# A change to a kernel

A Trainium2 kernel in raw Bass. Each change is traced through the code before it is run; then its result is given, and at the end why.

## The kernel

This version passes the check below. Parts that the changes do not touch are left out, as marked.

~~~python
from contextlib import ExitStack
import numpy as np
import concourse.bass as bass
from concourse import mybir
F32 = mybir.dt.float32
F32R = mybir.dt.float32r
I32 = mybir.dt.int32
U32 = mybir.dt.uint32
ALU = mybir.AluOpType
ACT = mybir.ActivationFunctionType
AX = mybir.AxisListType.X
NB, N, D = 8, 512, 256
TT = N // 128
NT = NB * TT
NU = NB * 8
E, HID = 8, 256
# ... lines 17 to 23 left out
EPS = float(np.finfo(np.float32).eps)
# ... lines 25 to 36 left out
def program(nc, T):
    ctx = ExitStack()
    def sem(name):
        return ctx.enter_context(nc.semaphore(name))
    def dram(name, shape):
        return nc.dram_tensor(name, shape, F32).ap()
    with ctx:
        def sb(name, shape, dt=F32, c=ctx):
            return c.enter_context(nc.sbuf_tensor(name, shape, dt))
# ... lines 46 to 56 left out
            return rows.rearrange("(p t) d -> p t d", p=128)
# ... lines 58 to 64 stand in the diff
        stage = sb("stage", [128, 2, 512])
        WO = sb("WO", [128, 8, D])
        bh = sb("bh", [128, 48], F32R)
        bl = sb("bl", [128, 48], F32R)
        w1 = sb("w1", [128, NT])
        w2 = sb("w2", [128, NT])
# ... lines 71 to 104 left out
        d_cst, v_mh, d_gw = sem("d_cst"), sem("v_mh"), sem("d_gw")
        d_wo = sem("d_wo")
        d_w1s, p_w1, d_w1o, d_w, d_w2 = (sem(n) for n in ("d_w1s", "p_w1", "d_w1o", "d_w", "d_w2"))
        r_ms, r_rk, r_op, r_sl, r_c = (sem(n) for n in ("r_ms", "r_rk", "r_op", "r_sl", "r_c"))
        d_sc, d_z, r_cn, r_tab, r_et, r_sel = (sem(n) for n in ("d_sc", "d_z", "r_cn", "r_tab", "r_et", "r_sel"))
        d_id, r_val, r_st, r_ls = (sem(n) for n in ("d_id", "r_val", "r_st", "r_ls"))
        d_g, f_x = [sem(f"d_g{i}") for i in range(4)], sem("f_x")
        a_whi, v_wlo = sem("a_whi"), sem("v_wlo")
        d_st = [sem(f"d_st{i}") for i in range(8)]
        d_b0, a_bh, v_bl, d_b1 = sem("d_b0"), sem("a_bh"), sem("v_bl"), sem("d_b1")
        class Phase:
            def __init__(self, s, nx):
                self.m_x, self.m_qk, self.m_v, self.m_s = (sem(n + s) for n in ("m_x", "m_qk", "m_v", "m_s"))
                self.m_t, self.m_o, self.m_y = (sem(n + s) for n in ("m_t", "m_o", "m_y"))
                self.m_h, self.m_lg = sem("m_h" + s), sem("m_lg" + s)
# ... lines 120 to 130 stand in the diff
                self.d_x = [sem(f"d_x{i}{s}") for i in range(nx)]
                self.d_h, self.d_r = sem("d_h" + s), sem("d_r" + s)
# ... lines 133 to 319 left out
        def places(e, ph, k, piece):
# ... lines 321 to 328 left out
            elif piece == 2:
                e.scalar_tensor_tensor(pl[:, 1, 0:n], v, 0.0, cst[:, C_PAD + off:C_PAD + off + n], ALU.is_equal,
                                       ALU.mult).then_inc(r_st, 1)
            elif piece == 3:
                e.tensor_scalar(w, v, -1.0, 0.0, ALU.add, ALU.max).then_inc(r_st, 1)
# ... lines 334 to 336 left out
            else:
                e.scalar_tensor_tensor(place[:, off:off + n], v, -1.0, pl[:, 1, 0:n], ALU.add, ALU.add).then_inc(r_ls, 1)
        def attention_a():
            c = ExitStack()
            def b(name, shape, dt=F32):
# ... lines 342 to 348 stand in the diff
                Wl = b("Wl", [128, 2, 3072], F32R)
# ... lines 350 to 361 left out
                X = b("X", [128, 3, TT, D])
                xn = b("xn", [128, TT, D])
                mn, rs, rc = (b(n, [128, 3, 4]) for n in ("mn", "rs", "rc"))
                sts, mvs, ves, rstds, hh, ss, r2, lg, v8, i8, if8, dv = gate_buffers(b)
# ... lines 366 to 379 left out
                def tensor(e):
# ... lines 381 to 494 left out
                    def outproj(bt, half):
# ... lines 496 to 509 left out
                        for t2 in range(2):
                            t = half * 2 + t2
                            for ch in range(8):
                                i = e.matmul(bank[7][:, t2 * 256:t2 * 256 + 256], OT[:, ch, t * 128:(t + 1) * 128],
# ... lines 514 to 520 stand in the diff
                            if bt < NB - 1:
                                e.wait_ge(v_v, 8 * bt + 15)
                        else:
                            e.wait_ge(q.a_hT, 2 * bt + 1)
                        turn4(hh, kc, q.m_h)
# ... lines 526 to 532 stand in the diff
                                             gw[:, kc], start=kc == 0, stop=kc == 1)
# ... lines 534 to 592 left out
                def scalar(e):
# ... lines 594 to 616 left out
                    def exps(h):
# ... lines 618 to 621 left out
                        for t in range(TT):
                            ps = P[:, pb, OFF[t]:OFF[t] + (t + 1) * 128]
                            i = e.activation(ps, ps, ACT.Exp, bias=mn[:, pb, t:t + 1], scale=-1.0,
                                             accum_out=rs[:, pb, t:t + 1])
# ... lines 626 to 634 left out
                    def heads(u):
                        e.wait_ge(q.m_o, u + 1)
                        if u == 0:
                            e.wait_ge(v_wlo, 12)
# ... lines 639 to 652 stand in the diff
                            e.wait_ge(q.m_lg, bt)
                        if kc == 0 and bt == 0:
                            e.wait_ge(d_w1o, 32 * E)
                        e.copy(hT[:, kc], bank[7][:]).then_inc(q.a_hT, 1)
                    def ratio(bt):
                        e.wait_ge(q.v_top, 11 * bt + 10)
                        e.activation(dv[:], dv[:], ACT.Exp).then_inc(q.a_ev, 1)
# ... lines 660 to 673 left out
                    e.copy(bh[:], stage[:, 0, 0:48]).then_inc(a_bh, 1)
                    high(2, 0)
                    for u in range(NU):
                        bt, p = divmod(u, 8)
                        nx = bt + 1 < NB
                        for hl in range(2):
                            h = 2 * u + hl
                            copy_p(h, 0)
                            copy_p(h, 1)
# ... lines 683 to 690 stand in the diff
                                high(u + 2 + hl, 1 - hl)
                            if p == 1 and nx:
                                x_high(bt + 1, hl)
                            if p == 3 and bt and hl:
                                gate_high(bt - 1, 0)
# ... lines 696 to 702 stand in the diff
                        cs = slice(cn * 512, (cn + 1) * 512)
# ... lines 704 to 706 left out
                    def stats(w, bt, t):
                        if t == 0 and w == 0:
                            e.wait_ge(q.d_x[bt % 3], 16 * (bt // 3) + 16)
                        elif t == 0:
                            e.wait_ge(q.v_x1, 2 * bt + 2)
                        e.bn_stats(sts[:, w, t], X[:, bt % 3, t]).then_inc(q.v_st[w], 1)
                    def gather_stats(w, bt):
# ... lines 714 to 717 left out
                    def normal(w, bt, t):
                        if t == 0:
                            e.wait_ge(q.p_rs[w], 2 * bt + 2)
                            if w == 0 and bt > 2:
                                e.wait_ge(q.d_r, 16 * bt - 32)
                            elif w:
                                e.wait_ge(q.m_x, turned(min(bt + 1, NB - 1), 1))
                                if bt > NB - 3:
# ... lines 726 to 742 stand in the diff
                                        ALU.subtract).then_inc(q.v_xT, 1)
# ... lines 744 to 771 left out
                    def residual(bt, half):
                        k = bt % 3
                        e.wait_ge(q.m_y, 2 * bt + half + 1)
                        e.wait_ge(p_xb, 4 * bt + 4)
                        xh = X[:, k, 2 * half:2 * half + 2]
# ... lines 777 to 782 stand in the diff
                        if bt:
                            if at in (15, 16, 17, 18):
                                stats(1, bt - 1, at - 15)
                            elif at == 19:
# ... lines 787 to 794 stand in the diff
                                top_two(e, q, 1, bt - 1, lg, v8, i8, if8, dv)
                            elif at == 50:
                                top_two(e, q, 2, bt - 1, lg, v8, i8, if8, dv)
# ... lines 798 to 845 left out
                    e.tensor_tensor(bl[:], stage[:, 0, 0:48], bh[:].bitcast(F32), ALU.subtract).then_inc(v_bl, 1)
                    e.memset(ones[:], 1.0)
# ... lines 848 to 853 stand in the diff
                        for hl in range(2):
# ... lines 855 to 868 left out
                            if p == 1 and nx:
# ... lines 870 to 895 stand in the diff
                    def copy_k(u):
                        bt, p = divmod(u - 2, 8)
                        if u == 0:
                            e.wait_ge(p_xb, 4)
                            e.wait_ge(p_qs, 4)
# ... lines 901 to 913 stand in the diff
                            e.wait_ge(d_sc, 128 * bt - 128)
# ... lines 915 to 926 left out
                    def scale(h):
                        e.wait_ge(q.v_rc, h + 1)
                        e.wait_ge(p_kd, 2 * min((h + 4) // 2, NU))
                        for t in range(TT):
                            w = (t + 1) * 128
                            ps = P[:, h % 3, OFF[t]:OFF[t] + w]
# ... lines 933 to 944 stand in the diff
                    e.wait_ge(d_cst, 32)
                    e.wait_ge(v_mh, 1)
                    deviation(0, 0)
                    scale_q(0)
# ... lines 949 to 955 stand in the diff
                    for u in range(NU):
                        bt, p = divmod(u, 8)
                        scale(2 * u + 1)
# ... lines 959 to 963 left out
                        else:
                            scale(2 * u + 2)
                        if p == 3 and bt:
# ... lines 967 to 978 stand in the diff
                            for n in range(4):
# ... lines 980 to 983 left out
# ... lines 984 to 990 stand in the diff
                    e.dma_start(cst[:], T["c_cst"]).then_inc(d_cst, 16)
                    e.dma_start(bout[:], T["b_out"].partition_broadcast(128)).then_inc(d_cst, 16)
                    e.dma_start(X[:, 0], T["x"][0].rearrange("(t p) d -> p t d", p=128)).then_inc(q.d_x[0], 16)
                    for n in range(12):
# ... lines 995 to 1001 stand in the diff
                        if n >= 8:
                            e.wait_ge(v_wlo, n - 7)
                        e.dma_start(OT[:, n % 8], T["qkv"][0][:, kc, cn * 512:(cn + 1) * 512]).then_inc(d_st[n % 8], 16)
                    e.dma_start(stage[:, 0, 0:48], T["mlp_b"]).then_inc(d_b0, 16)
# ... lines 1006 to 1009 left out
                    e.wait_ge(v_z, 1)
# ... lines 1011 to 1013 left out
                    for bt in range(NB):
# ... lines 1015 to 1022 left out
                        if bt == 0:
                            e.wait_ge(d_b1, 32)
                            for i, k in enumerate(W1_ORDER):
# ... lines 1026 to 1030 left out
                                e.dma_start(w1lD[:, k], stage[:].rearrange("p a b -> p (a b)")).then_inc(d_w1o, 16)
# ... lines 1032 to 1035 left out
        def attention_b(experts_finals, q_a):
            c = ExitStack()
            def b(name, shape, dt=F32):
                return sb(f"{name}_1", shape, dt, c)
# ... lines 1040 to 1045 stand in the diff
                tab = b("tab", [128, 3, 512])
                xn = b("xn", [128, TT, D])
# ... lines 1048 to 1052 left out
                yg = b("yg", [128, 4, 2, D])
                V = b("V", [128, 2, TT, 512])
                PT = b("PT", [128, 2, WIDE])
                xl = b("xl", [128, TT, D])
# ... lines 1057 to 1060 left out
                X = b("X", [128, 3, TT, D])
                OT = b("OT", [128, 8, 512])
                sts, mvs, ves, rstds, hh, ss, r2, lg, v8, i8, if8, dv = gate_buffers(b)
# ... lines 1064 to 1072 left out
                def tensor(e):
# ... lines 1074 to 1175 left out
                    def outproj(bt, half):
# ... lines 1177 to 1188 left out
                        for t2 in range(2):
                            t = half * 2 + t2
                            for ch in range(8):
                                i = e.matmul(bank[7][:, t2 * 256:t2 * 256 + 256], OT[:, ch, t * 128:(t + 1) * 128],
# ... lines 1193 to 1199 stand in the diff
                            e.wait_ge(q.a_hT, 2 * bt + 1)
                        turn4(hh, kc, q.m_h)
                    def gate_logits(bt):
                        e.wait_ge(q.a_hT, 2 * bt + 2)
# ... lines 1204 to 1263 left out
                def scalar(e):
# ... lines 1265 to 1281 left out
                    def exps(u, half):
# ... lines 1283 to 1287 left out
                        for t in (2 * half, 2 * half + 1):
                            ps = P[:, pb, OFF[t]:OFF[t] + (t + 1) * 128]
                            i = e.activation(ps, ps, ACT.Exp, bias=mn[:, pb, t:t + 1], scale=-1.0,
                                             accum_out=rs[:, pb, t:t + 1])
                        if half:
                            i.then_inc(q.a_exp, 1)
                    def scale(u):
# ... lines 1295 to 1307 left out
                    def heads(u):
                        e.wait_ge(q.m_o, u + 1)
# ... lines 1310 to 1328 stand in the diff
                    experts_over(e)
# ... lines 1330 to 1338 left out
                    for u in range(NU):
# ... lines 1340 to 1362 left out
                        if u + 1 < NU:
                            scale(u + 1)
# ... lines 1365 to 1379 stand in the diff
                        g, x = bt * TT + t, X[:, bt % 3, t]
                        if n == 0:
                            e.wait_ge(q.d_x[bt % 3], 16 * (bt // 3) + 16)
                            e.wait_ge(d_yg, 32 * bt + 32)
                        if j:
                            e.wait_ge(v_cb, 8 * bt + n)
                        e.scalar_tensor_tensor(x, yg[:, t, j], (w1, w2)[j][:, g:g + 1], x, ALU.mult,
# ... lines 1387 to 1393 stand in the diff
                    def gather_stats(w, bt):
# ... lines 1395 to 1398 left out
                    def normal(w, bt, t):
                        if t == 0:
                            e.wait_ge(q.p_rs[w], 2 * bt + 2)
                            if w == 0 and bt:
                                e.wait_ge(q.m_x, turned(bt - 1, 1))
                            elif w and bt:
# ... lines 1405 to 1419 stand in the diff
                                        ALU.subtract).then_inc(q.v_xT, 1)
# ... lines 1421 to 1443 left out
                    def residual(bt, half):
# ... lines 1445 to 1449 left out
                    def between(u, s):
                        bt, p = divmod(u, 8)
                        at = 7 * p + s
                        if bt:
                            if at in (5, 6):
                                stats(1, bt - 1, 2 * (at - 5))
                                stats(1, bt - 1, 2 * (at - 5) + 1)
                            elif at == 7:
                                gather_stats(1, bt - 1)
# ... lines 1459 to 1467 stand in the diff
                                route(e, q, 1, bt - 1, 0)
# ... lines 1469 to 1472 left out
                        if bt == NB - 1:
                            if at in AT_LIST:
                                listing(e, 1, 0, AT_LIST.index(at))
# ... lines 1476 to 1484 stand in the diff
                        if bt and bt + 1 < NB and at in (2, 3):
                            normal(0, bt + 1, 2 * (at - 2))
# ... lines 1487 to 1514 left out
                    for u in range(NU):
# ... lines 1516 to 1537 left out
                        if p == 0 and bt:
                            residual(bt - 1, 1)
                        between(u, 5)
# ... lines 1541 to 1547 stand in the diff
                        e.tensor_scalar(ves[:, w], mvs[:, w, :, 1], 1e-5, None, ALU.add).then_inc(q.p_rs[w], 1)
# ... lines 1549 to 1561 stand in the diff
                            e.wait_ge(q.a_q, 2 * (u - 1) + j + 1)
                            e.wait_ge(p_lo, 2 * (u - 1) + j + 1)
                        e.tensor_tensor(rf[:, j], rp[:, j, 0], rp[:, j, 1], ALU.add).then_inc(p_rf, 1)
# ... lines 1565 to 1578 left out
                    for u in range(NU):
# ... lines 1580 to 1588 left out
                        if p == 2 and bt == 0:
# ... lines 1590 to 1600 stand in the diff
                            for a in range(4):
# ... lines 1602 to 1605 left out
                        if p == 0 and bt > 1:
                            for n in range(4, 8):
# ... lines 1608 to 1615 stand in the diff
                    if bt > 2:
                        e.wait_ge(q.p_xs, bt - 2)
# ... lines 1618 to 1624 stand in the diff
                    e.wait_ge(q_a.m_y, 2 * NB)
# ... lines 1626 to 1631 left out
                    e.dma_start(tab[:], T["tab"][1]).then_inc(d_tab, 16)
                    fetch(e, 1)
                    fetch(e, 2)
                    for bt in range(1, NB):
                        if bt == NB - 1:
                            fetch_ids(e, 1, 0)
                        store(bt - 1)
                        if bt + 2 < NB:
                            fetch(e, bt + 2)
                            fetch_x(e, bt + 2)
                    return store
            return (tensor, scalar, vector, gpsimd, sync), q
        d_br, v_bz = sem("d_br"), sem("v_bz")
        d_y = [sem(f"d_y{i}") for i in range(2)]
        a_fx, v_fx, f_up, v_gl, a_sg, v_ac = (
            sem(n) for n in ("a_fx", "v_fx", "f_up", "v_gl", "a_sg", "v_ac"))
        f_a, a_at, f_dn, a_y = (sem(n) for n in ("f_a", "a_at", "f_dn", "a_y"))
        d_end, a_fin, v_fin, d_xr = (sem(n) for n in ("d_end", "a_fin", "v_fin", "d_xr"))
        def experts(ph, q):
# ... lines 1651 to 1653 left out
            BL = NB - 1
            def b(name, shape, dt=F32):
                return sb(f"{name}f_{ph}", shape, dt, c)
            with c:
# ... lines 1658 to 1691 left out
                def tensor(e, late):
# ... lines 1693 to 1754 left out
                    for a in range(NS):
# ... lines 1756 to 1769 left out
                        elif a == 14:
                            e.wait_ge(q.v_lg, NB)
# ... lines 1772 to 1774 left out
                            tally(e, ph, 1)
# ... lines 1776 to 1782 stand in the diff
                        e.wait_ge(f_x, T0 + a + 1)
# ... lines 1784 to 1786 left out
                    def gate(a):
# ... lines 1788 to 1790 left out
                        e.activation(sg[:, a % 2], gl[:, a % 2], ACT.Sigmoid, scale=ALPHA).then_inc(a_sg, 1)
# ... lines 1792 to 1817 left out
                    for a in range(NS):
# ... lines 1819 to 1823 left out
                        if a + 2 < NS:
# ... lines 1825 to 1831 stand in the diff
                            gate_high(BL, 1)
                        elif a == 12:
                            ratio(BL)
                    if last:
                        for bt in range(NB):
                            for t in range(TT):
                                g = bt * TT + t
                                if t == 0:
                                    e.wait_ge(d_st[bt], STAGED[bt] + 32)
# ... lines 1841 to 1847 stand in the diff
                        e.wait_ge(a_fx, T0 + a + 1)
                        e.tensor_tensor(XTl[:, k], src, XTh[:, k].bitcast(F32), ALU.subtract).then_inc(v_fx, 1)
                    def act(a):
# ... lines 1851 to 1856 left out
                        e.scalar_tensor_tensor(li[:, k], li[:, k], 1.0, gl[:, k], ALU.add, ALU.mult).then_inc(v_gl, 1)
# ... lines 1858 to 1868 left out
                    def behind(a):
                        if a == 0:
                            residual(BL, 1)
                        elif a == 1:
                            for t in range(TT):
                                stats(1, BL, t)
                            gather_stats(1, BL)
# ... lines 1876 to 1884 stand in the diff
                            route(e, q, ph, BL, 0)
# ... lines 1886 to 1927 left out
                def gpsimd(e, late):
                    deviation, mean_square, residual = late
# ... lines 1930 to 1936 left out
                    for a in range(NS):
                        if a + 6 < NS:
                            gather(e, ph, q, a + 6)
                        if a < 8:
                            put_ids(e, ph, BL - 1, a)
                        elif 16 <= a < 24:
# ... lines 1943 to 1951 stand in the diff
                    for k in range(2):
                        e.wait_ge(d_y[k], 16 * (ph + 1) * ((NS + 1 - k) // 2))
                def sync(e, store):
                    def flat(w):
                        return w.bitcast(F32).rearrange("p x k n -> p x (k n)")
                    if not last:
                        e.dma_start(flat(W1l[:]), w1lD).then_inc(d_w, 16)
                        e.dma_start(flat(W1h[:, W1_STAY:E]), w1hD[:, W1_STAY:E]).then_inc(d_w, 16)
                        e.dma_start(W2[:], T["w2"]).then_inc(d_w2, 16)
# ... lines 1961 to 2021 left out
        def _(e):
            late = first[1](e)
            second[1](e, late)
            late = third[1](e)
            fourth[1](e, late)
        @block.vector
        def _(e):
            late = first[2](e)
            second[2](e, late)
            late = third[2](e)
            fourth[2](e, late)
        @block.gpsimd
        def _(e):
            late = first[3](e)
            second[3](e, late)
            late = third[3](e)
            fourth[3](e, late)
        @block.sync
        def _(e):
            late = first[4](e)
            second[4](e, late)
            late = third[4](e)
# ... lines 2044 to 2075 left out
def kernel(**inputs):
# ... lines 2077 to 2084 left out
    arrays = dict(constants())
    arrays["x"] = g["attn_a_x"]
    arrays["qkv0"] = rows(g["attn_a_w_qkv"])
    arrays["qkv1"] = rows(_np.concatenate([g[f"attn_b_w_a{n}"].reshape(D, 1024) for n in "qkv"], axis=1))
    arrays["wo0"] = rows(g["attn_a_w_out"])
    arrays["wo1"] = rows(g["attn_b_w_ao"].reshape(1024, D))
    arrays["b_out"] = g["attn_a_b_out"]
    arrays["norm_w"] = g["ffn_norm_w"]
    arrays["gate_wT"] = rows(_np.ascontiguousarray(g["ffn_gate_w"].T))
    arrays["gate_b"] = g["ffn_gate_b"]
    m1 = g["ffn_mlp1_w"].reshape(E, HID, 2, D).transpose(0, 2, 1, 3).reshape(E, 2 * HID, 2, 128)
    arrays["w1"] = _np.ascontiguousarray(m1.transpose(3, 0, 2, 1).reshape(128, E, 4 * HID))
    m2 = g["ffn_mlp2_w"].reshape(E, D, 2, 128)
# ... lines 2098 to 2113 left out
~~~

## The check

Each version is built for the chip and then run in the instruction-level simulator with its race detector on. The run must end, and the outputs must be finite and agree with the reference within bounds. A version can fail by a data race, a semaphore race, a deadlock, NaN or inf, wrong values, a read of memory that it has not written, or a refusal by the build. The simulator fills memory that was never written with NaN and refuses most reads of bytes that still belong to an earlier tile.

## Change 1, to the kernel above

~~~diff
--- before.py
+++ after.py
@@ -58,7 +58,7 @@
         cst = sb("cst", [128, C_N])
         ident = cst[:, C_ID:C_ID + 128]
         bout = sb("bout", [128, D])
-        nw = sb("nw", [128, D])
+        nw = sb("nw", [128, 2])
         gw = sb("gw", [128, 2, E])
         gb = sb("gb", [128, E])
         mhalf = sb("mhalf", [128, TT])
@@ -120,11 +120,11 @@
                 self.a_xT, self.a_q, self.a_exp, self.a_pt = (sem(n + s) for n in ("a_xT", "a_q", "a_exp", "a_pt"))
                 self.a_o = sem("a_o" + s)
                 self.n_p = sem("n_p" + s)
-                self.a_ss, self.a_hT, self.a_ev = (sem(n + s) for n in ("a_ss", "a_hT", "a_ev"))
+                self.a_h, self.a_hT, self.a_ev = (sem(n + s) for n in ("a_h", "a_hT", "a_ev"))
                 self.v_xT, self.v_mx, self.v_rc = (sem(n + s) for n in ("v_xT", "v_mx", "v_rc"))
                 self.v_x1 = sem("v_x1" + s)
                 self.v_st = [sem("v_st0" + s), sem("v_st1" + s)]
-                self.v_xn, self.v_xl, self.v_h, self.v_lg = (sem(n + s) for n in ("v_xn", "v_xl", "v_h", "v_lg"))
+                self.v_xn, self.v_xl, self.v_lg = (sem(n + s) for n in ("v_xn", "v_xl", "v_lg"))
                 self.v_top, self.v_w = sem("v_top" + s), sem("v_w" + s)
                 self.p_rs = [sem("p_rs0" + s), sem("p_rs1" + s)]
                 self.p_r2, self.p_xs = sem("p_r2" + s), sem("p_xs" + s)
@@ -342,7 +342,7 @@
                 return sb(f"{name}_0", shape, dt, c)
             q = Phase("", 3)
             v_q, v_v, p_kd, p_xb, v_kz = (sem(n) for n in ("v_q", "v_v", "p_kd", "p_xb", "v_kz"))
-            v_z = sem("v_z")
+            v_z, v_gw, v_w1 = sem("v_z"), sem("v_gw"), sem("v_w1")
             d_tab, p_qs = sem("d_tab"), sem("p_qs")
             with c:
                 Wh = b("Wh", [128, 2, 3072], F32R)
@@ -514,7 +514,7 @@
                                              WO[:, ch], start=ch == 0, stop=ch == 7)
                         i.then_inc(q.m_y, 1)
                     def gate_turn(bt, kc):
-                        e.wait_ge(q.v_h, bt + 1)
+                        e.wait_ge(q.a_h, bt + 1)
                         if kc == 0:
                             e.wait_ge(q.v_x1, 2 * bt + 2)
                             e.wait_ge(q.v_xT, turned(min(bt + 2, NB - 1), 1))
@@ -526,7 +526,7 @@
                     def gate_logits(bt):
                         e.wait_ge(q.a_hT, 2 * bt + 2)
                         if bt == 0:
-                            e.wait_ge(d_gw, 48)
+                            e.wait_ge(v_gw, 1)
                         for t in range(TT):
                             for kc in range(2):
                                 i = e.matmul(bank[7][:, t * E:(t + 1) * E], hT[:, kc, t * 128:(t + 1) * 128],
@@ -639,14 +639,15 @@
                         if u > 7:
                             e.wait_ge(q.m_y, 2 * (u // 8))
                         e.copy(OT[:, u % 8], bank[6][:]).then_inc(q.a_o, 1)
-                    def squares(bt):
+                    def gate_in(bt):
                         e.wait_ge(q.v_xl, 4 * bt + 4)
+                        e.wait_ge(q.p_r2, 5 * bt + 5)
                         if bt:
                             e.wait_ge(q.d_h, 16 * bt)
                             e.wait_ge(q.m_h, 2 * bt)
                         for t in range(TT):
-                            i = e.activation(hh[:, t], xn[:, t], ACT.Square, accum_out=ss[:, t:t + 1])
-                        i.then_inc(q.a_ss, 1)
+                            i = e.activation(hh[:, t], xn[:, t], ACT.Copy, scale=r2[:, t:t + 1])
+                        i.then_inc(q.a_h, 1)
                     def gate_high(bt, kc):
                         e.wait_ge(q.m_h, 2 * bt + kc + 1)
                         if kc == 0 and bt:
@@ -683,8 +684,8 @@
                             if p == 5 and hl == 0 and bt:
                                 ratio(bt - 1)
                             copy_p(h, 2)
-                            if p == 2 and hl and bt:
-                                squares(bt - 1)
+                            if p == 3 and hl == 0 and bt:
+                                gate_in(bt - 1)
                             if h + 2 < 2 * NU:
                                 exps(h + 2)
                             if u + 2 + hl < NU:
@@ -696,7 +697,7 @@
                             if p == 4 and bt and hl == 0:
                                 gate_high(bt - 1, 1)
                         heads(u)
-                    return squares, gate_high, ratio
+                    return gate_in, gate_high, ratio
                 def vector(e):
                     def split(n):
                         cn, kc = SPLIT[n]
@@ -726,17 +727,6 @@
                                     e.wait_ge(q.d_r, 16 * bt)
                         e.tensor_scalar(xn[:, t], X[:, bt % 3, t], mvs[:, w, t, 0:1], rstds[:, w, t:t + 1],
                                         ALU.subtract, ALU.mult).then_inc((q.v_xn, q.v_xl)[w], 1)
-                    def gate_in(bt, t):
-                        if t == 0:
-                            e.wait_ge(q.p_r2, 2 * bt + 2)
-                            if bt == 0:
-                                e.wait_ge(d_gw, 48)
-                            else:
-                                e.wait_ge(q.d_h, 16 * bt)
-                                e.wait_ge(q.m_h, 2 * bt)
-                        i = e.scalar_tensor_tensor(hh[:, t], xn[:, t], r2[:, t:t + 1], nw[:], ALU.mult, ALU.mult)
-                        if t == TT - 1:
-                            i.then_inc(q.v_h, 1)
                     def x_low(bt, kc):
                         e.wait_ge(q.a_xT, turned(bt, kc))
                         e.tensor_tensor(xTl[:, bt % 2, kc], bank[7][:], xTh[:, bt % 2, kc].bitcast(F32),
@@ -777,6 +767,14 @@
                         e.tensor_tensor(xh, bank[7][:].rearrange("p (t d) -> p t d", t=2), xh,
                                         ALU.add).then_inc(q.v_x1, 1)
                     AT_LIST = (15, 16, 17, 22, 23, 24, 25, 26, 27, 28, 33, 34, 35, 36, 37, 38)
+                    def gate_norm():
+                        e.wait_ge(d_gw, 48)
+                        e.tensor_tensor(gw[:], gw[:], nw[:].rearrange("p (k a) -> p k a", a=1).broadcast_to([128, 2, E]),
+                                        ALU.mult).then_inc(v_gw, 1)
+                    def norm_w1(i):
+                        e.wait_ge(d_w1s, 16 * i + 16)
+                        for kc in range(2):
+                            e.tensor_scalar(stage[:, kc], stage[:, kc], nw[:, kc:kc + 1], None, ALU.mult).then_inc(v_w1, 1)
                     def between(u, s):
                         bt, p = divmod(u, 8)
                         at = 10 * p + s
@@ -787,8 +785,6 @@
                                 gather_stats(1, bt - 1)
                             elif at in (22, 23, 24, 25):
                                 normal(1, bt - 1, at - 22)
-                            elif at in (31, 32, 33, 34):
-                                gate_in(bt - 1, at - 31)
                             elif at == 48:
                                 top_two(e, q, 0, bt - 1, lg, v8, i8, if8, dv)
                             elif at == 49:
@@ -848,6 +844,7 @@
                     e.memset(Sz[:], 0.0)
                     e.memset(tk[:], 0.0)
                     invert(0)
+                    gate_norm()
                     for u in range(NU):
                         bt, p = divmod(u, 8)
                         nx = bt + 1 < NB
@@ -870,26 +867,28 @@
                                 x_low(bt + 1, hl)
                             if p == 0 and bt:
                                 residual(bt - 1, hl)
+                        if bt == 0:
+                            norm_w1(p)
                         between(u, 8)
                         between(u, 9)
-                    return residual, stats, gather_stats, normal, gate_in, (lg, v8, i8, if8, dv)
+                    return residual, stats, gather_stats, normal, (lg, v8, i8, if8, dv)
                 def gpsimd(e):
                     def deviation(w, bt):
                         e.wait_ge(q.v_st[w], 5 * bt + 5)
                         e.tensor_scalar(ves[:, w], mvs[:, w, :, 1], 1e-5, None, ALU.add).then_inc(q.p_rs[w], 1)
                         e.wait_ge(q.p_rs[w], 2 * bt + 1)
                         e.tensor_tensor(rstds[:, w], ves[:, w], mhalf[:], ALU.pow).then_inc(q.p_rs[w], 1)
-                    def add_bias(bt):
-                        e.wait_ge(q.v_xn, 4 * bt + 4)
-                        for t in range(TT):
-                            e.tensor_tensor(X[:, bt % 3, t], X[:, bt % 3, t], bout[:], ALU.add).then_inc(p_xb, 1)
+                    def add_bias(bt, t):
+                        if t == 0:
+                            e.wait_ge(q.v_xn, 4 * bt + 4)
+                        e.tensor_tensor(X[:, bt % 3, t], X[:, bt % 3, t], bout[:], ALU.add).then_inc(p_xb, 1)
                     def scale_q(n):
                         e.wait_ge(d_st[n], 16)
                         e.tensor_tensor(OT[:, n], OT[:, n], PT[:, n // 6, 0:512], ALU.mult).then_inc(p_qs, 1)
                     def split_w1(i):
                         k = W1_ORDER[i]
                         raw, H = stage[:].rearrange("p a b -> p (a b)"), W1h[:, k % W1_STAY]
-                        e.wait_ge(d_w1s, 16 * i + 16)
+                        e.wait_ge(v_w1, 2 * i + 2)
                         e.tensor_copy(H, raw).then_inc(p_w1, 1)
                         e.wait_ge(p_w1, 2 * i + 1)
                         e.tensor_tensor(raw.bitcast(F32R), raw, H.bitcast(F32), ALU.subtract).then_inc(p_w1, 1)
@@ -901,13 +900,11 @@
                         elif p == 1 and bt + 1 < NB:
                             e.wait_ge(q.p_rs[0], 2 * bt + 4)
                         elif p == 2 and bt > 0:
-                            e.wait_ge(q.p_rs[1], 2 * bt)
-                        elif p == 3 and bt > 0:
-                            e.wait_ge(q.p_r2, 2 * bt)
+                            e.wait_ge(q.p_r2, 5 * bt)
                         elif p == 4 and bt > 0:
                             e.wait_ge(q.p_xs, bt)
-                        elif p == 5 and bt + 1 < NB:
-                            e.wait_ge(p_xb, 4 * bt + 8)
+                        if 2 < p < 7 and bt + 1 < NB:
+                            e.wait_ge(p_xb, 4 * bt + 2 + p)
                         if p == 0 and bt > 1:
                             e.wait_ge(d_sc, 128 * bt - 192)
                         elif p == 1 and bt > 1:
@@ -933,12 +930,18 @@
                             i = e.tensor_tensor(ps, ps, rc[:, h % 3, t:t + 1].broadcast_to([128, w]), ALU.mult)
                         i.then_inc(q.n_p, 1)
                     def mean_square(bt):
-                        e.wait_ge(q.a_ss, bt + 1)
-                        e.tensor_scalar(ves[:, 1], ss[:], 1.0 / D, EPS, ALU.mult, ALU.add).then_inc(q.p_r2, 1)
-                        e.wait_ge(q.p_r2, 2 * bt + 1)
-                        e.tensor_tensor(r2[:], ves[:, 1], mhalf[:], ALU.pow).then_inc(q.p_r2, 1)
+                        e.wait_ge(q.p_rs[1], 2 * bt + 2)
+                        e.tensor_tensor(ss[:], mvs[:, 1, :, 1], rstds[:, 1], ALU.mult).then_inc(q.p_r2, 1)
+                        e.wait_ge(q.p_r2, 5 * bt + 1)
+                        e.tensor_tensor(ss[:], ss[:], rstds[:, 1], ALU.mult).then_inc(q.p_r2, 1)
+                        e.wait_ge(q.p_r2, 5 * bt + 2)
+                        e.tensor_scalar(ss[:], ss[:], EPS, None, ALU.add).then_inc(q.p_r2, 1)
+                        if bt:
+                            e.wait_ge(q.a_h, bt)
+                        e.wait_ge(q.p_r2, 5 * bt + 3)
+                        e.tensor_tensor(r2[:], ss[:], mhalf[:], ALU.pow).then_inc(q.p_r2, 2)
                     def residual(bt):
-                        e.wait_ge(q.v_h, bt + 1)
+                        e.wait_ge(q.a_h, bt + 1)
                         e.tensor_tensor(xn[:], X[:, bt % 3], xn[:], ALU.add).then_inc(q.p_xs, 1)
                     for i in range(16):
                         e.memset(PT[:, i // 8, 64 * (i % 8):64 * (i % 8) + 64], 0.125 / SLOPES[i])
@@ -949,7 +952,8 @@
                     scale_q(1)
                     scale_q(6)
                     scale_q(7)
-                    add_bias(0)
+                    for t in range(TT):
+                        add_bias(0, t)
                     copy_k(0)
                     copy_k(1)
                     scale(0)
@@ -967,12 +971,11 @@
                             residual(bt - 1)
                         if p == 1 and bt:
                             deviation(1, bt - 1)
-                        if p == 2 and bt:
                             mean_square(bt - 1)
                         if p == 0 and bt + 1 < NB:
                             deviation(0, bt + 1)
-                        if p == 4 and bt + 1 < NB:
-                            add_bias(bt + 1)
+                        if 1 < p < 6 and bt + 1 < NB:
+                            add_bias(bt + 1, p - 2)
                         if bt == 0:
                             split_w1(u)
                         if p == 7 and bt and bt + 1 < NB:
@@ -984,7 +987,7 @@
                     return deviation, mean_square, residual
                 def sync(e):
                     def store(bt):
-                        e.wait_ge(q.v_h, bt + 1)
+                        e.wait_ge(q.a_h, bt + 1)
                         e.dma_start(hDv[0][bt], hh[:]).then_inc(q.d_h, 16)
                         e.wait_ge(q.p_xs, bt + 1)
                         e.dma_start(rDv[0][bt], xn[:]).then_inc(q.d_r, 16)
@@ -995,7 +998,7 @@
                         cn, kc = SPLIT[n]
                         if n == 8:
                             e.dma_start(tab[:], T["tab"][0]).then_inc(d_tab, 16)
-                            e.dma_start(nw[:], T["norm_w"].partition_broadcast(128)).then_inc(d_gw, 16)
+                            e.dma_start(nw[:], T["norm_w"].rearrange("(k p) -> p k", p=128)).then_inc(d_gw, 16)
                             e.dma_start(gw[:], T["gate_wT"]).then_inc(d_gw, 16)
                             e.dma_start(gb[:], T["gate_b"].partition_broadcast(128)).then_inc(d_gw, 16)
                             e.dma_start(WO[:], T["wo"][0]).then_inc(d_wo, 16)
@@ -1040,6 +1043,7 @@
             q = Phase("b", 3)
             a_v, v_rp, p_rf, p_lo = sem("a_v"), sem("v_rp"), sem("p_rf"), sem("p_lo")
             d_tab, d_yg, v_cb = sem("d_tabb"), sem("d_yg"), sem("v_cb")
+            a_yw, p_cb = sem("a_yw"), sem("p_cb")
             q.p_lo = p_lo
             with c:
                 Qh, Ql, Kh, Kl = (b(f"q{i}", [128, 2, 512], F32R) for i in range(4))
@@ -1193,7 +1197,7 @@
                                              WO[:, ch], start=ch == 0, stop=ch == 7)
                         i.then_inc(q.m_y, 1)
                     def gate_turn(bt, kc):
-                        e.wait_ge(q.v_h, bt + 1)
+                        e.wait_ge(q.a_h, bt + 1)
                         if kc == 0:
                             e.wait_ge(q.v_x1, 2 * bt + 2)
                         else:
@@ -1310,19 +1314,27 @@
                         if u > 7:
                             e.wait_ge(q.m_y, 2 * (u // 8))
                         e.copy(OT[:, u % 8], bank[6][:]).then_inc(q.a_o, 1)
-                    def squares(bt):
+                    def gate_in(bt):
                         e.wait_ge(q.v_xl, 4 * bt + 4)
+                        e.wait_ge(q.p_r2, 5 * bt + 5)
                         if bt:
                             e.wait_ge(q.d_h, 16 * bt)
                             e.wait_ge(q.m_h, 2 * bt)
                         for t in range(TT):
-                            i = e.activation(hh[:, t], xl[:, t], ACT.Square, accum_out=ss[:, t:t + 1])
-                        i.then_inc(q.a_ss, 1)
+                            i = e.activation(hh[:, t], xl[:, t], ACT.Copy, scale=r2[:, t:t + 1])
+                        i.then_inc(q.a_h, 1)
                     def gate_high(bt, kc):
                         e.wait_ge(q.m_h, 2 * bt + kc + 1)
                         if kc == 0 and bt:
                             e.wait_ge(q.m_lg, bt)
                         e.copy(hT[:, kc], bank[7][:]).then_inc(q.a_hT, 1)
+                    def weigh(bt):
+                        e.wait_ge(d_yg, 32 * bt + 32)
+                        for t in range(TT):
+                            for j in range(2):
+                                g = bt * TT + t
+                                i = e.activation(yg[:, t, j], yg[:, t, j], ACT.Copy, scale=(w1, w2)[j][:, g:g + 1])
+                        i.then_inc(a_yw, 1)
                     def ratio(bt):
                         e.wait_ge(q.v_top, 11 * bt + 10)
                         e.activation(dv[:], dv[:], ACT.Exp).then_inc(q.a_ev, 1)
@@ -1365,15 +1377,17 @@
                         if p == 4 and bt:
                             ratio(bt - 1)
                         if p == 2 and bt:
-                            squares(bt - 1)
+                            gate_in(bt - 1)
                         if p == 3 and bt:
                             gate_high(bt - 1, 0)
+                        if p == 1 and bt + 2 < NB:
+                            weigh(bt + 2)
                         heads(u)
                         if p == 3 and bt:
                             gate_high(bt - 1, 1)
                         if p == 4 and nx:
                             x_high(bt + 1, 0)
-                    return squares, gate_high, ratio
+                    return gate_in, gate_high, ratio
                 def vector(e):
                     def combine(bt, n):
                         t, j = divmod(n, 2)
@@ -1387,7 +1401,10 @@
                                                ALU.add).then_inc(v_cb, 1)
                     def stats(w, bt, t):
                         if t == 0 and w == 0:
-                            e.wait_ge(v_cb, 8 * bt + 8)
+                            if bt < 2:
+                                e.wait_ge(v_cb, 8 * bt + 8)
+                            else:
+                                e.wait_ge(p_cb, 8 * bt - 8)
                         elif t == 0:
                             e.wait_ge(q.v_x1, 2 * bt + 2)
                         e.bn_stats(sts[:, w, t], X[:, bt % 3, t]).then_inc(q.v_st[w], 1)
@@ -1405,15 +1422,6 @@
                                 e.wait_ge(q.d_r, 16 * bt)
                         e.tensor_scalar((xn, xl)[w][:, t], X[:, bt % 3, t], mvs[:, w, t, 0:1], rstds[:, w, t:t + 1],
                                         ALU.subtract, ALU.mult).then_inc((q.v_xn, q.v_xl)[w], 1)
-                    def gate_in(bt, t):
-                        if t == 0:
-                            e.wait_ge(q.p_r2, 2 * bt + 2)
-                            if bt:
-                                e.wait_ge(q.d_h, 16 * bt)
-                                e.wait_ge(q.m_h, 2 * bt)
-                        i = e.scalar_tensor_tensor(hh[:, t], xl[:, t], r2[:, t:t + 1], nw[:], ALU.mult, ALU.mult)
-                        if t == TT - 1:
-                            i.then_inc(q.v_h, 1)
                     def x_low(bt, kc):
                         e.wait_ge(q.a_xT, turned(bt, kc))
                         e.tensor_tensor(xTl[:, kc], bank[7 - 7 * kc][:], xTh[:, kc].bitcast(F32),
@@ -1459,9 +1467,6 @@
                             elif at in (10, 11):
                                 normal(1, bt - 1, 2 * (at - 10))
                                 normal(1, bt - 1, 2 * (at - 10) + 1)
-                            elif at in (21, 22):
-                                gate_in(bt - 1, 2 * (at - 21))
-                                gate_in(bt - 1, 2 * (at - 21) + 1)
                             elif at in (29, 30, 31, 32, 33):
                                 top_two(e, q, at - 29, bt - 1, lg, v8, i8, if8, dv)
                             elif at == 37:
@@ -1476,9 +1481,7 @@
                             elif at in (40, 41, 42, 43, 44, 45):
                                 places(e, 1, 0, at - 40)
                         if bt + 2 < NB:
-                            if at in (34, 36, 39, 41, 43, 45, 46, 48):
-                                combine(bt + 2, (34, 36, 39, 41, 43, 45, 46, 48).index(at))
-                            elif at in (50, 51, 52, 53):
+                            if at in (50, 51, 52, 53):
                                 stats(0, bt + 2, at - 50)
                             elif at == 54:
                                 gather_stats(0, bt + 2)
@@ -1541,7 +1544,7 @@
                         between(u, 6)
                         if p == 4 and nx:
                             x_low(bt + 1, 0)
-                    return residual, stats, gather_stats, normal, gate_in, (lg, v8, i8, if8, dv)
+                    return residual, stats, gather_stats, normal, (lg, v8, i8, if8, dv)
                 def gpsimd(e):
                     def deviation(w, bt):
                         e.wait_ge(q.v_st[w], 5 * bt + 5)
@@ -1549,13 +1552,28 @@
                         e.wait_ge(q.p_rs[w], 2 * bt + 1)
                         e.tensor_tensor(rstds[:, w], ves[:, w], mhalf[:], ALU.pow).then_inc(q.p_rs[w], 1)
                     def mean_square(bt):
-                        e.wait_ge(q.a_ss, bt + 1)
-                        e.tensor_scalar(ves[:, 1], ss[:], 1.0 / D, EPS, ALU.mult, ALU.add).then_inc(q.p_r2, 1)
-                        e.wait_ge(q.p_r2, 2 * bt + 1)
-                        e.tensor_tensor(r2[:], ves[:, 1], mhalf[:], ALU.pow).then_inc(q.p_r2, 1)
+                        e.wait_ge(q.p_rs[1], 2 * bt + 2)
+                        e.tensor_tensor(ss[:], mvs[:, 1, :, 1], rstds[:, 1], ALU.mult).then_inc(q.p_r2, 1)
+                        e.wait_ge(q.p_r2, 5 * bt + 1)
+                        e.tensor_tensor(ss[:], ss[:], rstds[:, 1], ALU.mult).then_inc(q.p_r2, 1)
+                        e.wait_ge(q.p_r2, 5 * bt + 2)
+                        e.tensor_scalar(ss[:], ss[:], EPS, None, ALU.add).then_inc(q.p_r2, 1)
+                        if bt:
+                            e.wait_ge(q.a_h, bt)
+                        e.wait_ge(q.p_r2, 5 * bt + 3)
+                        e.tensor_tensor(r2[:], ss[:], mhalf[:], ALU.pow).then_inc(q.p_r2, 2)
                     def residual(bt):
-                        e.wait_ge(q.v_h, bt + 1)
+                        e.wait_ge(q.a_h, bt + 1)
                         e.tensor_tensor(xl[:], X[:, bt % 3], xl[:], ALU.add).then_inc(q.p_xs, 1)
+                    def combine(bt):
+                        e.wait_ge(q.d_x[bt % 3], 16 * (bt // 3) + 16)
+                        e.wait_ge(a_yw, bt - 1)
+                        for j in range(2):
+                            for t in range(TT):
+                                x = X[:, bt % 3, t]
+                                if j:
+                                    e.wait_ge(p_cb, 8 * (bt - 2) + t + 1)
+                                e.tensor_tensor(x, x, yg[:, t, j], ALU.add).then_inc(p_cb, 1)
                     def rope(u, j):
                         e.wait_ge(v_rp, 2 * u + j + 1)
                         if u:
@@ -1590,11 +1608,12 @@
                             deviation(0, 1)
                         if p == 1 and bt:
                             deviation(1, bt - 1)
+                            mean_square(bt - 1)
+                        if p == 5 and bt + 2 < NB:
+                            combine(bt + 2)
                         if u + 3 < NU:
                             rope(u + 3, 0)
                             rope(u + 3, 1)
-                        if p == 2 and bt:
-                            mean_square(bt - 1)
                         if p == 3 and bt:
                             residual(bt - 1)
                         if u == NU - 1:
@@ -1608,8 +1627,10 @@
                                 put_ids(e, 1, bt - 2, n)
                     return deviation, mean_square, residual
                 def fetch(e, bt):
-                    if bt:
+                    if 0 < bt < 3:
                         e.wait_ge(v_cb, 8 * bt)
+                    elif bt:
+                        e.wait_ge(p_cb, 8 * bt - 16)
                     for j in range(2):
                         e.dma_start(yg[:, :, j], chosen(0, j, bt)).then_inc(d_yg, 16)
                 def fetch_x(e, bt):
@@ -1618,7 +1639,7 @@
                     e.dma_start(X[:, bt % 3], rDv[0][bt]).then_inc(q.d_x[bt % 3], 16)
                 def sync(e):
                     def store(bt):
-                        e.wait_ge(q.v_h, bt + 1)
+                        e.wait_ge(q.a_h, bt + 1)
                         e.dma_start(hDv[1][bt], hh[:]).then_inc(q.d_h, 16)
                         e.wait_ge(q.p_xs, bt + 1)
                         e.dma_start(rDv[1][bt], xl[:]).then_inc(q.d_r, 16)
@@ -1776,7 +1797,7 @@
                         elif a == 27:
                             pick(e, ph, 1)
                 def scalar(e, late):
-                    squares, gate_high, ratio = late
+                    gate_in, gate_high, ratio = late
                     def x_high(a):
                         k = a % 2
                         src = bank[2][:, 0:256].rearrange("p (a b) -> p a b", a=2)
@@ -1825,7 +1846,7 @@
                             gate(a + 2)
                         y_copy(a)
                         if a == 4:
-                            squares(BL)
+                            gate_in(BL)
                         elif a == 7:
                             gate_high(BL, 0)
                         elif a == 8:
@@ -1841,7 +1862,7 @@
                                 y1 = rooms[bt][:, 1, t]
                                 e.activation(y1, y1, ACT.Copy, scale=w2[:, g:g + 1]).then_inc(a_fin, 1)
                 def vector(e, late):
-                    residual, stats, gather_stats, normal, gate_in, top = late
+                    residual, stats, gather_stats, normal, top = late
                     def x_low(a):
                         k = a % 2
                         src = bank[2][:, 0:256].rearrange("p (a b) -> p a b", a=2)
@@ -1876,9 +1897,6 @@
                         elif a == 3:
                             for t in range(TT):
                                 normal(1, BL, t)
-                        elif a == 6:
-                            for t in range(TT):
-                                gate_in(BL, t)
                         elif a in (9, 10, 11, 12):
                             top_two(e, q, a - 9, BL, *top)
                         elif a == 13:
@@ -1943,9 +1961,8 @@
                             put_ids(e, ph, BL, a - 16)
                         if a == 2:
                             deviation(1, BL)
-                        elif a == 5:
                             mean_square(BL)
-                        elif a == 8:
+                        elif a == 7:
                             residual(BL)
                         scatter(a)
                 def all_chosen(e):
~~~

### Trace

1. The diff, hunk by hunk.
 - `nw` shrinks from [128, D] to [128, 2].
 - Phase semaphores: `a_ss` becomes `a_h`, and `v_h` goes.
 - Phase A adds `v_gw` and `v_w1`.
 - `gate_turn`, `store` and the GpSimd `residual` wait on `a_h`. `gate_logits` waits on `v_gw`.
 - ScalarE: `squares` becomes `gate_in`, writing `hh = xn * r2`, moved to p == 3, hl == 0. The VectorE `gate_in` and its slots 31-34 go.
 - VectorE adds `gate_norm` (gw *= nw) and `norm_w1` (stage *= nw).
 - GpSimd: `add_bias` is split over p = 2..5, the `copy_k` waits are renumbered, `split_w1` waits on `v_w1`, and `mean_square` has four operations that add 5 to `p_r2`.
 - The `nw` DMA now reads "(k p) -> p k".
 - Phase B has the same `gate_in` and `mean_square`. It adds `a_yw` and `p_cb`, ScalarE `weigh` at p == 1 and GpSimd `combine` at p == 5. The VectorE combine leaves the slots, and `stats` and `fetch` get new waits.
 - Experts: `gate_in(BL)` runs on ScalarE at a == 4, `mean_square(BL)` at a == 2, `residual(BL)` at a == 7.

2. Is the weight folding right? `w1` is laid out [128, E, 2, 512] with d = kc*128 + p, viewed through `stage` [128, 2, 512]. `nw[:, kc:kc+1]` holds norm_w[kc*128 + p], so each half gets its own factor. `gw` [128, 2, E] is multiplied by nw broadcast from [128, 2, 1]. hh then needs only xl*r2. The mean square of a zero-mean normalised row is var*rstd², and `mean_square` forms mvs*rstds*rstds + EPS, then the power. The arithmetic holds.

3. Who writes `nw` and `gw` before `gate_norm`? Sync issues the three loads at n == 8, ahead of its `v_wlo` wait, each adding 16. `e.wait_ge(d_gw, 48)` covers all three. PE then waits `v_gw` 1, raised by the VectorE write. Closed.

4. Can `norm_w1` stall phase A? At unit p, VectorE waits `d_w1s` 16p + 16. The single `stage` buffer should be refilled only after `split_w1(p-1)`, though the lines that say so are left out. In GpSimd unit p-1, `scale(2p)` needs `v_rc` 2p + 1. VectorE reaches `norm_w1(p)` only near the end of unit p, after its per-head work there. `add_bias(1, 0)` in GpSimd unit 2 waits `v_xn` 8, and `x_low(1, hl)` in VectorE unit 1 needs batch 1's xn transposed already. No cycle appears in the printed lines. `split_w1` waits `v_w1` 2i + 2, exactly two increments per chunk, so it reads scaled bytes.

5. `p_r2` counts. For bt = 0 the first three operations give 1, 2, 3, each waited for before its successor, and the last adds 2, giving 5. `gate_in(0)` waits for 5. For bt = 7 the values are 36, 37, 38 and then 40, and `gate_in` waits for 40. `copy_k` at p == 2, bt = 1 waits for 5, raised by `mean_square(0)` at p == 1. The Trainium skill gives compute semaphores increments of 1; whether an increment of 2 is refused is not settled by the printed lines. The value itself is consistent.

6. `copy_k` on its earliest calls. For u = 0, divmod(-2, 8) is (-1, 6), so the new `if 2 < p < 7` waits `p_xb` 4*(-1) + 2 + 6 = 4. All four `add_bias(0, t)` precede `copy_k(0)`. For u = 1, p = 7 and there is no wait. For bt = 0, p = 3 the value is 5, from `add_bias(1, 0)` in unit 2. For p = 6 it is 8, from t = 3. All reachable.

7. Lifetimes of `r2`, `mvs` and `hh`. The `r2` rewrite waits `a_h` bt, which is the end of `gate_in(bt-1)`. The next `gather_stats(1)` rewrites `mvs[:, 1]`. VectorE has by then consumed the previous gate logits, which lie behind `a_hT`, `m_h`, `a_h` and `p_r2`, hence behind the GpSimd read. `hh` is rewritten after `d_h` and `m_h`. `residual` waits `a_h` before overwriting the operand ScalarE reads. These close.

8. Phase B `combine` counts. `weigh(2)` raises `a_yw` to 1, and `combine(2)` waits bt - 1 = 1. `p_cb` then reaches 8. `stats(0, 2)` waits 8*2 - 8 = 8, and `fetch(3)` waits 8*3 - 16 = 8. For bt = 7, `stats` waits 48, which is six batches of eight. The second addition for tile t waits 8(bt-2) + t + 1, the first addition's completion. The counts agree.

9. Can `weigh` get its data where it is called? ScalarE calls it under `if p == 1 and bt + 2 < NB: weigh(bt + 2)`, and its first line is `e.wait_ge(d_yg, 32 * bt + 32)`.
 - At batch 0, p = 1 it wants 96: fetches 0, 1 and 2. `fetch(e, 1)` and `fetch(e, 2)` stand before the sync loop, so nothing in batch 1 is needed.
 - At batch 1, p = 1 it is `weigh(3)` and wants 128, so `fetch(3)` must have been issued and landed.
 Sync issues `fetch(3)` in its loop at bt = 1, as `store(bt - 1)` and then `fetch(e, bt + 2)`. `store(0)` begins with `e.wait_ge(q.a_h, bt + 1)`, that is `a_h` >= 1.

10. Who raises phase B's `a_h` to 1? Only ScalarE's `gate_in(0)`, called by `if p == 2 and bt: gate_in(bt - 1)`, at batch 1, p = 2. That is one unit after `weigh(3)` on the same in-order stream. The ring is: ScalarE waits `d_yg` 128; sync has supplied 96 and waits `a_h` 1 before `fetch(3)`; `a_h` 1 comes from ScalarE one unit later.

11. Could another line break the ring? `a_h` has no other increment in the phase B code, and the VectorE `gate_in` that raised `v_h` is gone. `store(0)` also waits `p_xs` 1, from a GpSimd `residual` that itself waits `a_h` 1. An unseen early `fetch(3)` would contradict the loop's own `fetch(bt + 2)` and the 32-per-batch count of `d_yg`. In the earlier version the combine of batch 3 began at slot 34, p = 4 of batch 1, after `v_h` at slot 22, so sync could fetch in time. The new place at p == 1 is ahead of that.

12. The experts tail, briefly. `gate_in(BL)` at a == 4 follows VectorE's a == 3 and GpSimd's a == 2, and `residual(BL)` at a == 7 follows it. Nothing there fails earlier.

13. Weighing. Phase A and the first experts close on the printed lines; the increment of 2 and the unseen placement of `gate_turn` leave small doubts. The ring in batch 1 of phase B rests on printed waits and is met on every schedule. The forecast is a hang: ScalarE at `weigh(3)`, sync at `store(0)`, the other engines stopping behind them.

Verdict before the run: it deadlocks (chance of passing: 3 in 100).

### Result

The version was refused by the build.

~~~text
ValueError: Your last dimension for in_norm_w ap.ap=[[1, 128], [128, 2]] isn't contiguous! This results in O(n) DMAs for 1 element each. Fix or silence with `dma_start(..., allow_slow_non_contiguous=True)` or `with nc.allow_non_contiguous_dma(reason=...)`, which add [1, 1] padding
  line 2128, in kernel: program(nc, t)
  line 2056, in program: @block.sync
  line 2058, in _: late = first[4](e)
  line 1001, in sync: e.dma_start(nw[:], T["norm_w"].rearrange("(k p) -> p k", p=128)).then_inc(d_gw, 16)
~~~

## Trying a fix

The message names the `nw` load. `T["norm_w"].rearrange("(k p) -> p k", p=128)` turns the flat vector into `[[1, 128], [128, 2]]`: 128 partitions one element apart, then two elements 128 apart. The last dimension is stepped, so every descriptor moves one element, and the build refuses it. The change set this off by replacing `partition_broadcast`. A repair can give each partition its two weights side by side; silencing the refusal would only step round it. The host is the place, as with `gate_wT`, which `kernel` already lays out with `rows`. No other printed load has this slip. The refusal also hid the ring of steps 9 and 10, which is mended by issuing `fetch(e, bt + 2)` before `store(bt - 1)`; its `p_cb` wait still protects `yg`.

~~~diff
--- before.py
+++ after.py
@@ -999,5 +999,5 @@
                         if n == 8:
                             e.dma_start(tab[:], T["tab"][0]).then_inc(d_tab, 16)
-                            e.dma_start(nw[:], T["norm_w"].rearrange("(k p) -> p k", p=128)).then_inc(d_gw, 16)
+                            e.dma_start(nw[:], T["norm_w"]).then_inc(d_gw, 16)
                             e.dma_start(gw[:], T["gate_wT"]).then_inc(d_gw, 16)
                             e.dma_start(gb[:], T["gate_b"].partition_broadcast(128)).then_inc(d_gw, 16)
@@ -1657,7 +1657,8 @@
                         if bt == NB - 1:
                             fetch_ids(e, 1, 0)
+                        if bt + 2 < NB:
+                            fetch(e, bt + 2)
                         store(bt - 1)
                         if bt + 2 < NB:
-                            fetch(e, bt + 2)
                             fetch_x(e, bt + 2)
                     return store
@@ -2107,5 +2108,5 @@
     arrays["wo1"] = rows(g["attn_b_w_ao"].reshape(1024, D))
     arrays["b_out"] = g["attn_a_b_out"]
-    arrays["norm_w"] = g["ffn_norm_w"]
+    arrays["norm_w"] = _np.ascontiguousarray(g["ffn_norm_w"].reshape(2, 128).T)
     arrays["gate_wT"] = rows(_np.ascontiguousarray(g["ffn_gate_w"].T))
     arrays["gate_b"] = g["ffn_gate_b"]
~~~

Row p of the host array holds weights p and 128 + p, the same values in contiguous pairs. `fetch(3)` now waits only for `p_cb` 8, raised by `combine(2)` in batch 0, so `weigh(3)` can proceed; `fetch_x` still follows `store`. The tensor's declared shape likely follows the host array, though those lines are left out. Left-out waits on `nw`, `stage` or batch 1 of phase B may still hide a race. A pass is more likely than not. Chance of passing: 66 in 100.

The patched version passed the check.

The run confirms that the contiguous load builds and that the whole patched version passes; it was not run on a chip. The host layout cures the refusal. The declared shape was a guess at left-out lines, labelled likely, and the pass bears it out. The reordering of `fetch` was not tested alone, so the ring is not proven by a run. In the new order `store(bt - 1)` sits behind the `p_cb` wait of `fetch(e, bt + 2)`.

## Why change 1 failed

The deciding rule comes from the message: in a raw Bass kernel like this one, the build takes a DMA whose last dimension is stepped only with an explicit permission. The Trainium skill's DMA page gives the cost behind it, one descriptor per element, and advises making the last dimension contiguous. Before the change, `T["norm_w"].partition_broadcast(128)` read the row in its stored order. The patch removes the strided read and uses neither permission.

On a chip. The build refuses this version, so no program exists and nothing reaches a chip.

The trace in hindsight. Step 3 missed the fault. Its counts hold, but it asked only who writes `nw` and `gw` before `gate_norm`, and took the `nw` load itself as acceptable. Step 2 had already used norm_w[kc*128 + p], which shows that neighbours in a row of `nw` lie 128 elements apart in the flat input.

The ring of steps 9 to 11 stands on the printed lines, but no run showed it, since the build error comes first. Step 13 therefore named the wrong first failure. The patched version does not have the ring: sync reaches `fetch(3)` without passing `store(0)`, and the `p_cb` count that it waits for comes from `combine(2)` in batch 0.

The doubt in step 5 about `then_inc(q.p_r2, 2)` is answered for the check: the patched version keeps that line and passes.

To carry over. When a change gives a DMA a new access pattern, by a transposing `rearrange` or otherwise, write out its step and count pairs before tracing semaphores, and see that the last dimension has step 1 or that the code gives one of the permissions that the message names; a small constant can be laid out in that order on the host.
